# Convolution mixer, routed experts, cross attention and ternary squared-ReLU MLP layers

A Trainium2 kernel in raw Bass, and a series of changes to it. Each change is traced through the code, then its result is given.

The kernel sorts steps by `TIMES` into one `SCHEDULE`, and each compute engine walks that list and runs its own part of each step. Results of the tensor engine go through eight PSUM banks, where `filled` semaphores announce a finished product and `drained` semaphores announce that a reader is done. The last layers run over five units of the batch: `turn_1` splits the normalised rows into a high part (scalar copy) and a low part (vector `residue`), `hidden` multiplies by `fc_t`, and `out` multiplies the squared, split activations by `proj_t`. Units 0 to 2 share `hid_t` and `x1t`. Units 3 and 4 use `hid_late` and `x1t_late`, which overlay the bytes of `w_split` and are written only after the last `up` product of the experts.

## The inputs

The reference program's inputs, by name, type and shape:

~~~text
x: float32 [8, 128, 256]
ctx_2048: float32 [8, 128, 256]
mask_BxS2_bk0: bool [8, 128]
g_xattn: float32 [2]
g_ffn: float32 [2]
L0_xattn_ssm_kernel: float32 [16, 256]
L0_xattn_D: float32 [16]
L0_ffn_gate_w: float32 [64, 256]
L0_ffn_mask_up_w: float32 [8, 256, 8]
L0_ffn_gate_proj_w: float32 [8, 176, 256]
L0_ffn_up_proj_w: float32 [8, 176, 256]
L0_ffn_down_proj_w: float32 [8, 256, 176]
L0_ffn_inv_map: int32 [8, 8]
L1_ffn_w_fc: float32 [640, 256]
L1_ffn_w_proj: float32 [256, 640]
~~~

## The kernel

This version passes the check below. Parts that the changes do not touch are left out, as marked.

~~~python
import numpy as np
import concourse.bass as bass
from concourse import mybir
F32, F32R, I32, U8 = mybir.dt.float32, mybir.dt.float32r, mybir.dt.int32, mybir.dt.uint8
ALU, ACT, AXX = mybir.AluOpType, mybir.ActivationFunctionType, mybir.AxisListType.X
P = 128
B, L = 8, 256
HEADS, HD = 16, 8
Q = 4
RQ = 2
RUNITS = B // RQ
NE, NG, GS = 64, 8, 8
NI = 176
GI = NG * NI
TILES = GI // P
CW = 2 * NI
NCH = GI // CW
NJ = 640
JT = NJ // P
TAPS = 5
YW = TAPS * HD
NKV = 3
KV_BY_DVE = [(0, 0)]
NPROD = 4
EXT = HD + TAPS - 1
ROWS = HD + 1
KPAD = 384
EPS = 1e-5
PART_TILES = [range(0, 4), range(4, 8), range(8, 11)]
NPART = len(PART_TILES)
WORDS = {"gate": 0, "up": 1}
TERNARY = ["fc", "proj"]
TOE_LOADS = [range(0, 2), range(2, 4), range(4, 8), range(8, 12), range(12, 16)]
UNITS = [range(0, 2), range(2, 4), range(4, 6), range(6, 7), range(7, 8)]
LATE_UNIT = 3
RING_LOADS = ["gate0", "gate1", "gate2", "up0", "up1", "up2", "down0", "down1"]
RING_LAST = {"gate0": ("turn_w", "gate", 1), "gate1": ("turn_w", "gate", 3), "gate2": ("turn_w", "gate", 5),
             "up0": ("turn_w", "up", 1), "up1": ("turn_w", "up", 3), "up2": ("turn_w", "up", 5),
             "down0": ("turn_down", 5), "down1": ("turn_down", 5)}
WARMS = [12, 0, 0]
KEEPS = [2, 1, 4, 2, 3, 1]
TIMES = {
    "weights": [-4492, -4480, -2066, -2061, -1755, -1687, -1214, -1195, -1096, -839, -794, -638, -627, -618, -618,
        -567, -486, -486, -257, -162, -82, 29, 186, 323, 323, 327, 449],
    "lows": [-592, -531, -399, -362, -190, -145, -58, -15],
    "consts": [-942],
    "onehot": [-23],
    "mu": [-1909, -1909],
    "mix1": [-1652, -1258, -340, -51, -5, -5],
    "kv0": [-4713, -3031, -2795, -1719, -1529],
    "conv0": [-5088, -4774, -4707, -4685, -4391, -2180, -2099, -1983, -1621, -1609, -1299, -1282, -1138, -1078,
        -950, -737],
    "gather0": [-2997, -2342, -1641, -1322, -1109, -1029, -471, -366],
    "att0": [-318, -20],
    "kv1": [-602, -122, 76, 140, 216, 236, 441, 511],
    "conv1": [107, 117, 142, 207, 282, 317, 320, 354, 412, 451, 451, 524, 532, 552, 597, 600],
    "gather1": [320, 407, 504, 518, 567, 598, 603, 627],
    "att1": [639, 658],
    "mask": [798],
    "ternary": [756, 782, 782, 843, 873, 892, 916, 928, 928, 933, 965, 989, 1050, 1093],
    "chunks": [429, 450, 589, 612, 627, 696, 741, 761, 793, 802, 828, 910, 910, 924, 965, 977, 991, 1087, 1138, 1172, 1363, 1370, 1486, 1643],
    "turns": [573, 613, 638, 704, 757, 766, 794, 818, 848, 909, 910, 925, 954, 968, 1037, 1093, 1109, 1138, 1259, 1365, 1383, 1525, 1626, 1745],
    "downs": [656, 782, 876, 928, 1038, 1143, 1446, 1797],
    "keeps": [143, 143, 153, 196, 260, 2008],
    "router0": [-257, -6, 43, 134, 146, 210, 265, 314, 381],
    "router1": [6, 395, 508, 525, 558, 617, 638, 644, 688],
    "router2": [655, 661, 696, 749, 761, 782, 814, 851, 889],
    "router3": [694, 711, 750, 902, 923, 937, 965, 971, 1038],
    "unit0": [787, 792, 812, 830, 920, 925, 934, 945, 970, 1097, 1122, 1161, 1229],
    "unit1": [940, 967, 995, 1048, 1069, 1104, 1111, 1139, 1162, 1280, 1280, 1442, 1610],
    "unit2": [1148, 1150, 1182, 1210, 1346, 1381, 1419, 1445, 1506, 1740, 1903, 1977, 2075],
    "unit3": [1565, 1606, 1706, 1782, 1807, 1926, 1995, 2000, 2133, 2695, 3479, 3479, 4138],
    "unit4": [1802, 1901, 1931, 1990, 2123, 2435, 2684, 3396, 3887, 4758, 4822, 5023, 5037],
    "low0": [1097, 1122, 1161],
    "low1": [1280, 1280, 1442],
    "low2": [1740, 1903, 1977],
    "low3": [2695, 3479, 3479],
    "low4": [4758, 4822, 5023],
}
def columns_of_part(c):
    return slice(P * PART_TILES[c].start, P * PART_TILES[c].stop)
def cut(c, size):
    cols = columns_of_part(c)
    edges = [cols.start] + [k for k in range(size, GI, size) if cols.start < k < cols.stop] + [cols.stop]
    return [(a // size, slice(a, b), slice(a - cols.start, b - cols.start)) for a, b in zip(edges, edges[1:])]
def make_schedule():
    def conv(half):
        return [[("conv", half, h)] + [("fold", half, h // 2)] * (h % 2) for h in range(HEADS)]
    def one_by_one(steps):
        return [[step] for step in steps]
    def router(r):
        return one_by_one((kind, "moe", r) if kind in ("stat", "norm") else (kind, r) for kind in (
            "stat", "norm", "turn_x", "logits", "top", "turn_top", "flat", "soft", "turn_soft"))
    def layer1(u):
        return one_by_one([("stat", "cross", u), ("norm", "cross", u), ("turn_0", u), ("scores", u), ("turn_p", u),
                           ("read", u), ("stat", "mlp", u), ("norm", "mlp", u), ("turn_1", u), ("hidden", u, 0),
                           ("hidden", u, 1), ("hidden", u, 2), ("out", u)])
    groups = HEADS // 2
    chains = {
# ... lines 100 to 128 left out
    for name, pieces in chains.items():
        timed += [(t, len(timed) + k, piece) for k, (t, piece) in enumerate(zip(TIMES[name], pieces, strict=True))]
        assert TIMES[name] == sorted(TIMES[name])
    start = [("warm", WARMS[0]), ("stat", "mix", 0), ("turn_ctx", 0, 0), ("turn_ctx", 0, 1), ("norm", "mix", 0),
             ("kv", 0, 0), ("warm", WARMS[1]), ("turn_q", 0, 0), ("turn_q", 0, 1), ("kv", 0, 1), ("warm", WARMS[2]), ("kv", 0, 2)]
    return start + [step for _, _, piece in sorted(timed) for step in piece]
def check_order(schedule):
    at = {step: i for i, step in enumerate(schedule)}
    for r in range(RUNITS):
        for b in range(r * RQ, (r + 1) * RQ):
            assert at["flat", r] < at["chunk", b, 0]
    for b in range(B):
        for c in range(NPART):
            assert at["chunk", b, c] < at["turn_a", b, c]
        assert at["turn_a", b, NPART - 1] < at["down", b]
    for u, bs in enumerate(UNITS):
        assert at["down", bs[-1]] < at["stat", "cross", u]
        if u:
            for kind in ("turn_0", "scores", "turn_p", "read", "turn_1", "out"):
                assert at[kind, u - 1] < at[kind, u]
            if u < LATE_UNIT:
                assert at["out", u - 1] < at["hidden", u, 0]
            else:
                assert at["hidden", u - 1, 2] < at["hidden", u, 0] and at["hid_lo", u - 1, 2] < at["hid_lo", u, 0]
                assert at["chunk", B - 1, NPART - 1] < at["turn_1", u]
        for jp in range(3):
            assert at["hidden", u, jp] < at["hid_lo", u, jp] < at["out", u]
            assert jp < 2 or at["hid_lo", u, jp - 2] < at["hidden", u, jp]
    assert at["mu_hi",] < at["mu_lo",] < at["mask_up", "gate", 0]
    assert at["consts",] < at["turn_att", 0, 0] and at["onehot",] < at["turn_top", 0]
    assert at["mask",] < at["scores", 0]
    for w in ("gate", "up"):
        for c in range(NCH):
            assert at["mask_up", w, c] < at["mask_lo", w, c] < at["turn_x", 0]
    assert at["tern_sum", "proj"] < at["out", 0]
    for half in range(2):
        assert at["gather", half, HEADS // 2 - 1] < at["turn_att", half, 0]
        for r in range(half * Q // RQ, (half + 1) * Q // RQ):
            assert at["turn_att", half, r % (Q // RQ)] < at["stat", "moe", r]
        for h in range(HEADS):
            assert at["conv", half, h] < at["gather", half, h // 2]
            if half or h >= 2 * NKV:
                assert at["kv", half, h // 2] < at["conv", half, h]
    assert at["conv", 0, HEADS - 1] < at["conv", 1, 0] and at["conv", 1, HEADS - 1] < at["stat", "moe", 2]
SCHEDULE = make_schedule()
check_order(SCHEDULE)
# ... lines 175 to 186 left out
    def free_one(choice, n):
        while choice[n % len(choice)] in held.values():
            n += 1
        return n
    def use(key, bank, reads):
        uses[key] = (bank, n_use[bank], n_read[bank], reads)
        n_use[bank] += 1
        n_read[bank] += reads
# ... lines 195 to 232 left out
USES = plan_psum()
NORMS = [s[1:] for s in SCHEDULE if s[0] == "stat"]
# ... lines 235 to 238 left out
def batches_of(which, k):
    if which == "mix":
        return range(k * Q, (k + 1) * Q)
    return range(k * RQ, (k + 1) * RQ) if which == "moe" else UNITS[k]
def columns_of(r):
    half, i = divmod(r * RQ, Q)
    return half, slice(i * P, (i + RQ) * P)
def rows_normed(which, k):
    return sum(len(batches_of(*m)) for m in NORMS[:NORMS.index((which, k)) + 1] if by_scalar(*m) == by_scalar(which, k))
def by_scalar(which, k):
    return which == "moe" and k > 0
def scalar_norms(n):
    return sum(by_scalar(*m) for m in NORMS[:n])
def scaled_late(which):
    return which in ("cross", "mlp")
HIDDEN = [(u, j) for _, u, j in (s for s in SCHEDULE if s[0] == "hidden")]
def build(nc, x, ctx_rows, mask, g_xattn, g_ffn, kernel_rev, skip, gate_w, mask_up_w, gate_p, up_p, down_p, inv_map,
          w_fc, w_proj, out):
    at = [((nc.sbuf_base + 31) // 32) * 32]
    def region(size):
        start = at[0]
        at[0] += -(-size // 32) * 32
        assert at[0] <= nc.sbuf_usable_end, at[0] - nc.sbuf_usable_end
        return start
    def sb(name, shape, dt=F32, offset=None):
        size = int(np.prod(shape[1:])) * (1 if dt == U8 else 4)
        return nc.alloc_sbuf_tensor_at(name, shape, dt, offset=region(size) if offset is None else offset)
    x_res = sb("x_res", [P, B, L])
    ctx = sb("ctx", [P, B, L])
    ctx_ext = sb("ctx_ext", [P, 2, HEADS, 2, Q, EXT])
    split_at = region(4 * 8 * GI)
    w_split = sb("w_split", [P, 2, 2, 2, GI], F32R, split_at)
    d_split = sb("d_split", [P, TILES, 2, L], F32R)
    m_stack = sb("m_stack", [P, 2, GI], F32R)
    fc_at = region(4 * 2 * NJ)
    fc_t = sb("fc_t", [P, 2, NJ], F32R, fc_at)
    proj_at = region(4 * JT * L)
    proj_t = sb("proj_t", [P, JT, L], F32R, proj_at)
    def router_rows(r, start):
        return (sb(f"rt{r}", [P, 4, RQ * NE], F32, start), sb(f"top_t{r}", [NE, RQ * P], F32, start + 16 * RQ * NE))
    assert 4 * (4 * RQ * NE + RQ * P) <= 4 * 2 * NJ <= 4 * JT * L
    router_mem = [router_rows(0, fc_at), router_rows(1, proj_at)]
    xt_at = region(4 * 2 * 2 * 512)
    xt = [sb("xt0", [P, 2, 2, 512], F32R, xt_at)]
    half_m = sb("half_m", [P, 2, CW], F32R, xt_at)
    soft_at = region(4 * 2 * 512)
    soft_t = [sb("soft_t0", [P, 2, 512], F32R, soft_at)]
    mu4 = sb("mu4", [P, 2, 4, 4 * 32], F32R, soft_at)
    mix_mat = sb("mix_mat", [P, P], F32R)
    ring_at = region(4 * TILES * 2 * P)
    a_t = sb("a_t", [P, TILES, 2, P], F32R, ring_at)
    a_at = region(4 * GI)
# ... lines 291 to 298 left out
    xn1 = sb("xn1", [P, 2, L])
    mixer_at = at[0]
    toe = sb("toe", [P, HEADS, 256])
    q_ext = sb("q_ext", [P, HEADS, 2 * Q, EXT])
    kv = sb("kv", [P, NKV, 4 * Q, TAPS, HD])
    prod = sb("prod", [P, NPROD, 2 * Q, ROWS, HD])
    fold_at = region(4 * 2 * 4 * Q * 4 * HD)
    fold = sb("fold", [P, 2, 4 * Q, HD, 4], F32, fold_at)
    lags = sb("lags", [HEADS, KPAD], F32, fold_at)
    lag_rows = nc.dram_tensor("lag_rows", (HEADS, KPAD), F32).ap()
    att = sb("att", [P, 2 * Q, HEADS, HD])
    mixer_end = at[0]
    at[0] = mixer_at
    xt.append(sb("xt1", [P, 2, 2, 512], F32R))
    soft_t.append(sb("soft_t1", [P, 2, 512], F32R))
    hid_at = region(4 * JT * 4 * P)
    hid_t = sb("hid_t", [P, JT, 2, 2 * P], F32R, hid_at)
    tern_w = sb("tern_w", [P, 2, 2 * NJ], F32, hid_at)
    x1t = sb("x1t", [P, 2, 2, 2 * P], F32R)
    hid_late = [sb(f"hid_late{k}", [P, JT, 2, P], F32R, split_at + 4 * JT * 2 * P * k) for k in range(2)]
    x1t_late = [sb(f"x1t_late{k}", [P, 2, 2, P], F32R, split_at + 4 * JT * 4 * P + 4 * 4 * P * k) for k in range(2)]
    hid_of = [hid_t, hid_t, hid_t] + hid_late
    x1t_of = [x1t, x1t, x1t] + x1t_late
    qt = sb("qt", [P, 2, 2 * P])
    neg = sb("neg", [P, B * P])
    s_att = sb("s_att", [P, 2, P])
    tern_tmp = sb("tern_tmp", [P, NJ])
    pt = sb("pt", [P, 2 * P])
    relu_at = region(4 * 4 * 512)
    relu = sb("relu", [P, 2, 512], F32, relu_at)
    hsq = sb("hsq", [P, 2, 512], F32, relu_at + 4 * 2 * 512)
    router_mem += [router_rows(r, relu_at + (r - 2) * 4 * (4 * RQ * NE + RQ * P)) for r in (2, 3)]
    rts, top_t = zip(*router_mem)
    assert at[0] <= mixer_end, at[0] - mixer_end
    at[0] = mixer_end
    mask_words = sb("mask_words", [P, B * P // 4], I32)
    mask_sb = mask_words[:, :].bitcast(U8)
# ... lines 336 to 338 left out
    router_t = sb("router_t", [P, 2, 2, NE], F32R)
    mu = sb("mu", [P, 2, NE])
    onehot = sb("onehot", [NE, NE])
    inv_i = sb("inv_i", [NE, NE], I32)
# ... lines 343 to 369 left out
    banks = [nc.alloc_psum_tensor(f"bank{k}", [P, 512], F32) for k in range(8)]
    filled = [nc.alloc_semaphore(f"filled{k}") for k in range(8)]
    drained = [nc.alloc_semaphore(f"drained{k}") for k in range(8)]
# ... lines 373 to 401 left out
    mu_wide = mu[:, :, :].rearrange("p t (a c) -> p (t a) c", c=32).unsqueeze(2).broadcast_to([P, 4, 2, 32])
    def mu_blocks(part, low):
        return mu4[:, part, :, :].rearrange("p b (k two c) -> p b k two c", two=2, c=32)[:, :, :, low, :]
    def psum(key):
        return banks[USES[key][0]]
    def claim(eng, key):
        bank, _, before, _ = USES[key]
        if before:
            eng.wait_ge(drained[bank], before)
    def fill(ins, key):
        ins.then_inc(filled[USES[key][0]], 1)
    def wait_filled(eng, key):
        bank, n, _, _ = USES[key]
        eng.wait_ge(filled[bank], n + 1)
    def wait_drained(eng, key, reads=None):
        bank, _, before, n = USES[key]
        eng.wait_ge(drained[bank], before + (n if reads is None else reads))
    def drain(ins, key):
        ins.then_inc(drained[USES[key][0]], 1)
    def group_no(half, g):
        return half * (HEADS // 2) + g
    def view(t, offset, dims):
        whole = t[:]
        return bass.AP(whole.tensor, whole.offset + offset, [list(whole.ap[0])] + [list(d) for d in dims])
    def updates_of_x(eng, which, k):
        if which == "mix":
            eng.wait_ge(x_loaded[1] if k else x_begun, 16)
        elif which == "moe":
            half, p = divmod(k, Q // RQ)
            wait_drained(eng, ("turn_att", half, p))
        elif which == "cross":
            for b in batches_of(which, k):
                wait_drained(eng, ("down", b))
        else:
            wait_drained(eng, ("read", k))
    def wait_normed(eng, which, k):
        eng.wait_ge(scaled if by_scalar(which, k) else normed, rows_normed(which, k))
    def turned(eng, which, k):
        if which == "mix":
            for t in range(2):
                wait_filled(eng, ("turn_q", k, t))
        else:
            wait_filled(eng, ("turn_0" if which == "cross" else "turn_1", k))
    def extended(step):
        kind, half, t = step
        src = psum(step)[:, :].rearrange("p (q h i) -> p q h i", q=Q, h=HEADS)
        dst = (ctx_ext[:, half, :, t, :, :] if kind == "turn_ctx" else
               q_ext[:, :, t * Q:(t + 1) * Q, :]).rearrange("p h q e -> p q h e")
        return [(dst[:, :, :, d0:d0 + n], src[:, :, :, s0:s0 + n]) for d0, s0, n in ((0, 0, HD), (HD, 0, EXT - HD))]
    def make_kv(eng, half, g):
        n = group_no(half, g)
        if n >= NKV:
            hf, gg = divmod(n - NKV, HEADS // 2)
            for h in (2 * gg, 2 * gg + 1):
                wait_filled(eng, ("conv", hf, h))
        base = (half * HEADS + 2 * g) * 2 * Q * EXT
        return eng.tensor_tensor(kv[:, n % NKV], view(ctx_ext, base, [[EXT, 4 * Q], [0, TAPS], [1, HD]]),
                                 view(ctx_ext, base, [[EXT, 4 * Q], [1, TAPS], [1, HD]]), ALU.mult)
    def mixer_free(eng):
        eng.wait_ge(gathered, HEADS)
        for h in (HEADS - 2, HEADS - 1):
            wait_filled(eng, ("conv", 1, h))
        for p in range(2):
            wait_filled(eng, ("turn_att", 1, p))
    block = nc.Block()
    with block:
        @block.sync
        def _(sp):
            def rows_of(src, half):
                return src[half * Q:(half + 1) * Q].rearrange("b p l -> p b l")
            def ring_load(n):
                name = RING_LOADS[n]
                if n >= 3:
                    wait_filled(sp, RING_LAST[RING_LOADS[n - 3]])
                slot = ring[n % 3]
                if name[:-1] in ("gate", "up"):
                    src = (gate_p if name[0] == "g" else up_p).rearrange("g i h -> (g i) h")
                    r0 = 4 * int(name[-1])
                    n_t = min(4, TILES - r0)
                    src = src[r0 * P:(r0 + n_t) * P, :].rearrange("(r p) h -> p r h", p=P)
                    dst = slot[:, 0:n_t * L].rearrange("p (r h) -> p r h", h=L)
                else:
                    kt = int(name[-1])
                    src = down_p[:, kt * P:(kt + 1) * P, :].rearrange("g h i -> h g i")
                    dst = slot[:, :].rearrange("p (g i) -> p g i", i=NI)
                sp.dma_start(dst, src).then_inc(ring_loaded[n % 3], 16)
            sp.dma_start(x_res[:, 0:2, :], x[0:2].rearrange("b p l -> p b l")).then_inc(x_begun, 16)
            sp.dma_start(x_res[:, 2:Q, :], x[2:Q].rearrange("b p l -> p b l")).then_inc(x_loaded[0], 16)
            sp.dma_start(ctx[:, 0:Q, :], rows_of(ctx_rows, 0)).then_inc(ctx_loaded[0], 16)
            sp.wait_ge(lags_stored, 16)
            for k, hs in enumerate(TOE_LOADS):
                src = bass.AP(lag_rows.tensor, hs.start * KPAD, [[1, P], [KPAD, len(hs)], [1, 256]])
                sp.dma_start(toe[:, hs.start:hs.stop, :], src).then_inc(toe_loaded[k], 16)
                if k in (1, 2):
                    ring_load(k - 1)
            ring_load(2)
            sp.dma_start(gates[:, 0:2], g_xattn.partition_broadcast(P)).then_inc(small_loaded, 16)
            sp.dma_start(gates[:, 2:4], g_ffn.partition_broadcast(P)).then_inc(small_loaded, 16)
            sp.dma_start(inv_i[:, :], inv_map.rearrange("a b -> (a b)").partition_broadcast(NE)).then_inc(small_loaded, 16)
            ring_load(3)
            ring_load(4)
            sp.dma_start(ctx[:, Q:B, :], rows_of(ctx_rows, 1)).then_inc(ctx_loaded[1], 16)
            ring_load(5)
            sp.dma_start(x_res[:, Q:B, :], rows_of(x, 1)).then_inc(x_loaded[1], 16)
            for n in range(6, len(RING_LOADS)):
                ring_load(n)
            sp.dma_start(mask_words[:, :], mask.rearrange("b m -> (b m)").partition_broadcast(P)).then_inc(mask_loaded, 16)
            mixer_free(sp)
            sp.dma_start(tern_w[:, 0].rearrange("p (r h) -> p r h", h=L),
                         w_fc.rearrange("(r p) h -> p r h", p=P)).then_inc(tern_loaded[0], 16)
            sp.dma_start(tern_w[:, 1].rearrange("p (r j) -> p r j", j=NJ),
                         w_proj.rearrange("(r p) j -> p r j", p=P)).then_inc(tern_loaded[1], 16)
            for u, bs in enumerate(UNITS):
                wait_drained(sp, ("out", u))
                sp.dma_start(out[bs.start:bs.stop].rearrange("b p l -> p b l"),
                             x_res[:, bs.start:bs.stop, :]).then_inc(stored, 16)
            sp.wait_ge(stored, 16 * len(UNITS))
        SMALL = 16 * 4
        @block.tensor
        def _(pe):
            def split_product(dst, lhs, rhs, start, stop):
                for i, (a, b) in enumerate(((0, 0), (1, 0), (0, 1))):
                    last = pe.matmul(dst, lhs(a), rhs(b), start=start and i == 0, stop=stop and i == 2)
                return last
            def turn(key, pieces, waits=()):
                claim(pe, key)
                for k, (piece, rows, cols) in enumerate(pieces):
                    last = pe.transpose(psum(key)[0:cols, k * rows:(k + 1) * rows], piece, ident[0:rows, 0:rows])
                fill(last, key)
            pe.wait_ge(consts_made, 2)
            for step in SCHEDULE:
# ... lines 533 to 553 left out
                elif kind in ("turn_0", "turn_1"):
                    u = step[1]
                    wait_normed(pe, "cross" if kind == "turn_0" else "mlp", u)
                    turn(step, [(xn1[:, k, t * P:(t + 1) * P], P, P) for t in range(2) for k in range(len(UNITS[u]))])
                elif kind == "conv":
# ... lines 559 to 567 left out
                    def pairs(t):
                        return kv[:, g % NKV, (2 * (h % 2) + t) * Q:(2 * (h % 2) + t + 1) * Q].rearrange(
                            "p q d j -> p q (d j)")
# ... lines 571 to 693 left out
                elif kind == "turn_a":
                    _, b, c = step
                    wait_drained(pe, ("up", b, c))
                    turn(step, [(act[:, r * P:(r + 1) * P], P, P) for r in PART_TILES[c]])
                elif kind == "down":
# ... lines 699 to 740 left out
                elif kind == "hidden":
                    _, u, jp = step
                    if u == 0 and jp == 0:
                        for p in range(3):
                            wait_drained(pe, ("turn_fc", p))
                    claim(pe, step)
                    n = P * len(UNITS[u])
                    for part in range(2):
                        wait_drained(pe, ("turn_1", u), part + 1)
                        for i, j in enumerate(range(2 * jp, min(2 * jp + 2, JT))):
                            for kt in range(2):
                                last = pe.matmul(psum(step)[:, i * n:(i + 1) * n],
                                                 fc_t[:, kt, j * P:(j + 1) * P], x1t_of[u][:, part, kt, 0:n],
                                                 start=part + i + kt == 0,
                                                 stop=part + kt == 2 and 2 * jp + i == min(2 * jp + 1, JT - 1))
                    fill(last, step)
                elif kind == "out":
                    u = step[1]
                    if u == 0:
                        for k in range(3):
                            wait_drained(pe, ("turn_proj", k))
                    claim(pe, step)
                    for k in range(len(UNITS[u])):
                        for j in range(JT):
                            if k == 0 and j % 2 == 0:
                                pe.wait_ge(hid_lo, 3 * u + j // 2 + 1)
                            for part in range(2):
                                last = pe.matmul(psum(step)[:, k * L:(k + 1) * L],
                                                 hid_of[u][:, j, part, k * P:(k + 1) * P],
                                                 proj_t[:, j, :], start=j + part == 0, stop=j + part == JT)
                    fill(last, step)
        @block.scalar
        def _(act_e):
            def copy(dst, src):
                return act_e.activation(dst, src, ACT.Copy)
            act_e.dma_start(skip_sb[:, :], skip.unsqueeze(1)).then_inc(lags_loaded, 16)
            act_e.dma_start(lags[:, :], kernel_rev).then_inc(lags_loaded, 16)
            act_e.wait_ge(consts_made, 1)
            copy(esum[:, 0, 0:1], ones[:, 0:1])
            act_e.wait_ge(lags_made, 1)
            act_e.dma_start(lag_rows, lags[:, :]).then_inc(lags_stored, 16)
            for step in SCHEDULE:
                kind = step[0]
                if kind == "consts":
                    act_e.wait_ge(small_loaded, SMALL)
                    act_e.activation(tg[:, :], gates[:, :], ACT.Tanh).then_inc(tanh_done, 1)
                elif kind == "mu_hi":
                    act_e.wait_ge(mu_loaded, 32)
                    for part in range(2):
                        copy(mu_blocks(part, 0), mu_wide).then_inc(mu4_made, 1)
                elif kind == "norm" and by_scalar(*step[1:]):
                    _, which, k = step
# ... lines 793 to 869 left out
                elif kind == "turn_x":
# ... lines 871 to 877 left out
                    wait_filled(act_e, step)
                    drain(copy(xt[half][:, :, 0, cols], psum(step)[:, :].rearrange("p (t n) -> p t n", t=2)), step)
                elif kind == "turn_0":
                    u = step[1]
                    wait_filled(act_e, step)
                    if u:
                        wait_filled(act_e, ("scores", u - 1))
                    n = P * len(UNITS[u])
                    drain(copy(qt[:, :, 0:n], psum(step)[:, 0:2 * n].rearrange("p (t n) -> p t n", t=2)), step)
                elif kind == "turn_1":
                    u = step[1]
                    wait_filled(act_e, step)
                    if u:
                        wait_filled(act_e, ("up", B - 1, NPART - 1) if u >= LATE_UNIT else ("hidden", u - 1, 2))
                    n = P * len(UNITS[u])
                    drain(copy(x1t_of[u][:, 0, :, 0:n], psum(step)[:, 0:2 * n].rearrange("p (t n) -> p t n", t=2)), step)
                elif kind == "top":
                    r = step[1]
                    act_e.wait_ge(shifted, r + 1)
                    act_e.activation(rts[r][:, 0, :], rts[r][:, 0, :], ACT.Exp).then_inc(router_exp, 1)
                elif kind == "turn_top":
                    r = step[1]
                    wait_filled(act_e, step)
                    drain(copy(top_t[r][:, :], psum(step)[0:NE, 0:RQ * P]), step)
                elif kind == "soft":
                    r = step[1]
                    act_e.wait_ge(soft_shifted, r + 1)
                    act_e.activation(rts[r][:, 1, :], rts[r][:, 1, :], ACT.Exp).then_inc(soft_exp, 1)
                elif kind == "turn_soft":
                    r = step[1]
                    half, cols = columns_of(r)
                    wait_filled(act_e, step)
                    drain(copy(soft_t[half][:, :, cols], psum(step)[:, :].rearrange("p (g n) -> p g n", g=2)), step)
                elif kind == "chunk":
                    _, b, c = step
                    n = b * NPART + c
# ... lines 914 to 917 left out
                    if n >= 2:
                        wait_drained(act_e, ("up", (n - 2) // NPART, (n - 2) % NPART))
                    drain(act_e.activation(silu[:, n % 2, 0:w_cols], psum(("gate", b, c))[:, 0:w_cols], ACT.Silu), ("gate", b, c))
                elif kind == "turn_a":
# ... lines 922 to 934 left out
                elif kind == "turn_p":
# ... lines 936 to 939 left out
                    n = P * len(UNITS[u])
                    drain(copy(pt[:, 0:n], psum(step)[:, 0:n]), step)
                elif kind == "hidden":
                    _, u, jp = step
                    n = HIDDEN.index((u, jp))
                    rows = P * len(UNITS[u])
                    j0, nj = 2 * jp, min(2, JT - 2 * jp)
                    wait_filled(act_e, step)
                    if n == 0:
                        wait_filled(act_e, ("flat", RUNITS - 1))
                        act_e.wait_ge(soft_made, RUNITS)
                    if n >= 2:
                        act_e.wait_ge(hid_sq, n - 1)
                    drain(act_e.activation(relu[:, n % 2, 0:nj * rows], psum(step)[:, 0:nj * rows], ACT.Relu), step)
                    wait_drained(act_e, step)
                    if jp == 0:
                        wait_filled(act_e, ("up", B - 1, NPART - 1) if u >= LATE_UNIT else ("out", u - 1) if u else
                                    ("turn_proj", 2))
                    act_e.activation(hid_of[u][:, j0:j0 + nj, 0, 0:rows], relu[:, n % 2, 0:nj * rows].rearrange(
                        "p (j c) -> p j c", c=rows), ACT.Square).then_inc(hid_hi, 1)
        @block.vector
        def _(dve):
            own = [0]
            def mine(ins):
                own[0] += 1
                ins.then_inc(dve_own, 1)
                dve.wait_ge(dve_own, own[0])
            def residue(dst, key, src, hi, reads=1):
                wait_drained(dve, key, reads)
                drain(dve.tensor_tensor(dst, src, hi.bitcast(F32), ALU.subtract), key)
            dve.wait_ge(consts_made, 4)
            mine(dve.tensor_scalar(pidx[:, 1:2], pidx[:, 0:1], 3, 3, ALU.logical_shift_right, ALU.bitwise_and))
# ... lines 972 to 975 left out
            pairs = [t[:, :].rearrange("p (n k c) -> p n k c", n=2, c=32) for t in (mix_mat, ident)]
            dve.tensor_tensor(pairs[0], pairs[1][:, :, ::-1, :], pairs[1], ALU.subtract).then_inc(mix_made, 1)
            for step in SCHEDULE:
                kind = step[0]
                if kind == "onehot":
                    dve.wait_ge(small_loaded, SMALL)
                    mine(dve.tensor_scalar(inv_i[:, :], inv_i[:, :], NE - 1, NE - 1, ALU.bitwise_and, ALU.bitwise_and))
                    mine(dve.tensor_copy(inv_f[:, :], inv_i[:, :]))
                    dve.tensor_scalar(onehot[:, :], inv_f[:, :], pidx_f[0:NE, 0:1], None, ALU.is_equal).then_inc(onehot_made, 1)
                elif kind == "mu_lo":
                    dve.wait_ge(mu4_made, 2)
                    dve.tensor_tensor(mu_blocks(0, 1), mu_wide, mu_blocks(0, 0).bitcast(F32), ALU.subtract).then_inc(mu4_made, 1)
                elif kind == "stat":
                    _, which, k = step
# ... lines 990 to 1010 left out
                elif kind == "norm" and not by_scalar(*step[1:]):
# ... lines 1012 to 1027 left out
                    if scaled_late(which):
                        for i, b in enumerate(batches_of(which, k)):
                            dve.tensor_scalar(xn1[:, i, :], x_res[:, b, :], mv[:, n % 2, i, 0:1], None,
                                              ALU.subtract).then_inc(normed, 1)
                        continue
                    for i, b in enumerate(batches_of(which, k)):
# ... lines 1034 to 1122 left out
                elif kind == "tern_sign":
                    _, name, part = step
                    k = TERNARY.index(name)
                    w = tern_w[:, k, part * NJ:(part + 1) * NJ]
                    dve.wait_ge(tern_low, 2 * k + part + 1)
                    dve.scalar_tensor_tensor(out=w, in0=w, scalar=tern[:, k, 2:3], in1=tern_tmp[:, :], op0=ALU.is_gt,
                                             op1=ALU.subtract).then_inc(tern_made, 1)
                elif kind == "mask":
                    dve.wait_ge(mask_loaded, 16)
                    mixer_free(dve)
                    mine(dve.tensor_reduce(valid[:, 0, :], mask_sb.rearrange("p (b m) -> p b m", b=B), AXX, ALU.max))
                    dve.tensor_scalar(valid[:, 1, :], valid[:, 0, :], tg[:, 1:2], None, ALU.mult).then_inc(valid_made, 1)
                    mine(dve.tensor_scalar(neg[:, :], mask_sb, -1.0, 1e30, ALU.add, ALU.mult))
                elif kind == "turn_x":
                    half, cols = columns_of(step[1])
                    residue(xt[half][:, :, 1, cols], step, psum(step)[:, :].rearrange("p (t n) -> p t n", t=2),
                            xt[half][:, :, 0, cols])
                elif kind == "turn_1":
                    n = P * len(UNITS[step[1]])
                    residue(x1t_of[step[1]][:, 1, :, 0:n], step, psum(step)[:, 0:2 * n].rearrange("p (t n) -> p t n", t=2),
                            x1t_of[step[1]][:, 0, :, 0:n])
                elif kind == "logits":
                    r = step[1]
                    if r == Q // RQ:
                        mixer_free(dve)
                    wait_filled(dve, step)
                    z = psum(step)[:, 0:RQ * 2 * NE].rearrange("p (q a e) -> p q e a", q=RQ, a=2)
                    r0 = rts[r][:, 0, :].rearrange("p (q e) -> p q e", q=RQ)
                    r1 = rts[r][:, 1, :].rearrange("p (q e) -> p q e", q=RQ)
                    drain(dve.tensor_reduce(r1, z, AXX, ALU.add), step)
# ... lines 1153 to 1156 left out
                elif kind == "top":
# ... lines 1158 to 1168 left out
                    mine(last)
                    dve.tensor_tensor(v[3], v[1], v[2], ALU.subtract).then_inc(chosen, 1)
                elif kind == "flat":
                    r = step[1]
# ... lines 1173 to 1185 left out
                    dve.tensor_tensor(v1, v2, gmax[:, 0, 0:RQ * NG].unsqueeze(2).broadcast_to([P, RQ * NG, GS]),
                                      ALU.subtract).then_inc(soft_shifted, 1)
                elif kind == "soft":
                    r = step[1]
# ... lines 1190 to 1201 left out
                    dve.tensor_tensor(parts[:, :, 2:4, :].bitcast(F32R), src, parts[:, :, 0:2, :],
                                      ALU.subtract).then_inc(soft_made, 1)
                elif kind == "chunk":
                    _, b, c = step
                    n = b * NPART + c
                    wait_drained(dve, ("gate", b, c))
                    wait_filled(dve, ("up", b, c))
                    if n == 0:
                        wait_filled(dve, ("turn_down", 5))
# ... lines 1211 to 1253 left out
                elif kind == "hidden":
                    _, u, jp = step
                    n = HIDDEN.index((u, jp))
                    rows = P * len(UNITS[u])
                    w = min(2, JT - 2 * jp) * rows
                    wait_drained(dve, step)
                    if n == 0:
                        wait_filled(dve, ("flat", RUNITS - 1))
                        dve.wait_ge(soft_made, RUNITS)
                    if n >= 2:
                        dve.wait_ge(hid_lo, n - 1)
                    dve.tensor_tensor(hsq[:, n % 2, 0:w], relu[:, n % 2, 0:w], relu[:, n % 2, 0:w],
                                      ALU.mult).then_inc(hid_sq, 1)
                elif kind == "hid_lo":
                    _, u, jp = step
                    n = HIDDEN.index((u, jp))
                    rows = P * len(UNITS[u])
                    j0, nj = 2 * jp, min(2, JT - 2 * jp)
                    dve.wait_ge(hid_hi, n + 1)
                    dve.wait_ge(hid_sq, n + 1)
                    dve.tensor_tensor(hid_of[u][:, j0:j0 + nj, 1, 0:rows],
                                      hsq[:, n % 2, 0:nj * rows].rearrange("p (j c) -> p j c", c=rows),
                                      hid_of[u][:, j0:j0 + nj, 0, 0:rows].bitcast(F32), ALU.subtract).then_inc(hid_lo, 1)
                elif kind == "out":
                    u = step[1]
                    wait_filled(dve, step)
                    dve.wait_ge(gain_made, u + 1)
                    for k, b in enumerate(UNITS[u]):
                        drain(dve.scalar_tensor_tensor(out=x_res[:, b, :], in0=psum(step)[:, k * L:(k + 1) * L],
                                                       scalar=gain[:, u, k:k + 1], in1=x_res[:, b, :], op0=ALU.mult,
                                                       op1=ALU.add), step)
        @block.gpsimd
        def _(pool):
# ... lines 1287 to 1299 left out
            for step in SCHEDULE:
                kind = step[0]
                if kind == "stat":
# ... lines 1303 to 1312 left out
                    if scaled_late(which):
                        pool.tensor_tensor(late[:, int(which == "mlp"), k, 0:rows], ve[:, n % 2, 0:rows],
                                           (minus1 if which == "mlp" else mhalf)[:, 0:rows], ALU.pow).then_inc(rstd_done, 1)
                    else:
                        users = [m for m in NORMS[n % 2:n:2] if not scaled_late(m[0])]
# ... lines 1318 to 1325 left out
                elif kind == "tern_sign":
# ... lines 1327 to 1329 left out
                    if k or part:
                        pool.wait_ge(tern_made, 2 * k + part)
                    pool.tensor_scalar(tern_tmp[:, :], tern_w[:, k, part * NJ:(part + 1) * NJ], tern[:, k, 3:4], None,
                                       ALU.is_lt).then_inc(tern_low, 1)
# ... lines 1334 to 1373 left out
def kernel(**inputs):
# ... lines 1375 to 1387 left out
    args = {n: nc.dram_tensor(f"in_{n}", v.shape, mybir.dt.from_np(v.dtype), kind="ExternalInput").ap()
            for n, v in arrays.items()}
    out = nc.dram_tensor("out_x", (B, P, L), F32, kind="ExternalOutput").ap()
# ... lines 1391 to 1394 left out
~~~

## The check

Each version is built for the chip and then run in the instruction-level simulator with its race detector on. The run must end, and the outputs must be finite and agree with the reference within bounds. A version can fail by a data race (a PSUM bank conflict among them), a semaphore race, a deadlock, NaN or inf, wrong values, a read of memory that it has not written, or a refusal by the build. The simulator fills memory that was never written with NaN and refuses most reads of bytes that still belong to an earlier tile.

## Change 1, to the kernel above

~~~diff
--- before.py
+++ after.py
@@ -32,7 +32,6 @@
 TERNARY = ["fc", "proj"]
 TOE_LOADS = [range(0, 2), range(2, 4), range(4, 8), range(8, 12), range(12, 16)]
 UNITS = [range(0, 2), range(2, 4), range(4, 6), range(6, 7), range(7, 8)]
-LATE_UNIT = 3
 RING_LOADS = ["gate0", "gate1", "gate2", "up0", "up1", "up2", "down0", "down1"]
 RING_LAST = {"gate0": ("turn_w", "gate", 1), "gate1": ("turn_w", "gate", 3), "gate2": ("turn_w", "gate", 5),
              "up0": ("turn_w", "up", 1), "up1": ("turn_w", "up", 3), "up2": ("turn_w", "up", 5),
@@ -146,11 +145,7 @@
         if u:
             for kind in ("turn_0", "scores", "turn_p", "read", "turn_1", "out"):
                 assert at[kind, u - 1] < at[kind, u]
-            if u < LATE_UNIT:
-                assert at["out", u - 1] < at["hidden", u, 0]
-            else:
-                assert at["hidden", u - 1, 2] < at["hidden", u, 0] and at["hid_lo", u - 1, 2] < at["hid_lo", u, 0]
-                assert at["chunk", B - 1, NPART - 1] < at["turn_1", u]
+            assert at["out", u - 1] < at["hidden", u, 0]
         for jp in range(3):
             assert at["hidden", u, jp] < at["hid_lo", u, jp] < at["out", u]
             assert jp < 2 or at["hid_lo", u, jp - 2] < at["hidden", u, jp]
@@ -315,10 +310,6 @@
     hid_t = sb("hid_t", [P, JT, 2, 2 * P], F32R, hid_at)
     tern_w = sb("tern_w", [P, 2, 2 * NJ], F32, hid_at)
     x1t = sb("x1t", [P, 2, 2, 2 * P], F32R)
-    hid_late = [sb(f"hid_late{k}", [P, JT, 2, P], F32R, split_at + 4 * JT * 2 * P * k) for k in range(2)]
-    x1t_late = [sb(f"x1t_late{k}", [P, 2, 2, P], F32R, split_at + 4 * JT * 4 * P + 4 * 4 * P * k) for k in range(2)]
-    hid_of = [hid_t, hid_t, hid_t] + hid_late
-    x1t_of = [x1t, x1t, x1t] + x1t_late
     qt = sb("qt", [P, 2, 2 * P])
     neg = sb("neg", [P, B * P])
     s_att = sb("s_att", [P, 2, P])
@@ -750,7 +741,7 @@
                         for i, j in enumerate(range(2 * jp, min(2 * jp + 2, JT))):
                             for kt in range(2):
                                 last = pe.matmul(psum(step)[:, i * n:(i + 1) * n],
-                                                 fc_t[:, kt, j * P:(j + 1) * P], x1t_of[u][:, part, kt, 0:n],
+                                                 fc_t[:, kt, j * P:(j + 1) * P], x1t[:, part, kt, 0:n],
                                                  start=part + i + kt == 0,
                                                  stop=part + kt == 2 and 2 * jp + i == min(2 * jp + 1, JT - 1))
                     fill(last, step)
@@ -766,7 +757,7 @@
                                 pe.wait_ge(hid_lo, 3 * u + j // 2 + 1)
                             for part in range(2):
                                 last = pe.matmul(psum(step)[:, k * L:(k + 1) * L],
-                                                 hid_of[u][:, j, part, k * P:(k + 1) * P],
+                                                 hid_t[:, j, part, k * P:(k + 1) * P],
                                                  proj_t[:, j, :], start=j + part == 0, stop=j + part == JT)
                     fill(last, step)
         @block.scalar
@@ -888,9 +879,9 @@
                     u = step[1]
                     wait_filled(act_e, step)
                     if u:
-                        wait_filled(act_e, ("up", B - 1, NPART - 1) if u >= LATE_UNIT else ("hidden", u - 1, 2))
+                        wait_filled(act_e, ("hidden", u - 1, 2))
                     n = P * len(UNITS[u])
-                    drain(copy(x1t_of[u][:, 0, :, 0:n], psum(step)[:, 0:2 * n].rearrange("p (t n) -> p t n", t=2)), step)
+                    drain(copy(x1t[:, 0, :, 0:n], psum(step)[:, 0:2 * n].rearrange("p (t n) -> p t n", t=2)), step)
                 elif kind == "top":
                     r = step[1]
                     act_e.wait_ge(shifted, r + 1)
@@ -953,9 +944,8 @@
                     drain(act_e.activation(relu[:, n % 2, 0:nj * rows], psum(step)[:, 0:nj * rows], ACT.Relu), step)
                     wait_drained(act_e, step)
                     if jp == 0:
-                        wait_filled(act_e, ("up", B - 1, NPART - 1) if u >= LATE_UNIT else ("out", u - 1) if u else
-                                    ("turn_proj", 2))
-                    act_e.activation(hid_of[u][:, j0:j0 + nj, 0, 0:rows], relu[:, n % 2, 0:nj * rows].rearrange(
+                        wait_filled(act_e, ("out", u - 1) if u else ("turn_proj", 2))
+                    act_e.activation(hid_t[:, j0:j0 + nj, 0, 0:rows], relu[:, n % 2, 0:nj * rows].rearrange(
                         "p (j c) -> p j c", c=rows), ACT.Square).then_inc(hid_hi, 1)
         @block.vector
         def _(dve):
@@ -1139,8 +1129,8 @@
                             xt[half][:, :, 0, cols])
                 elif kind == "turn_1":
                     n = P * len(UNITS[step[1]])
-                    residue(x1t_of[step[1]][:, 1, :, 0:n], step, psum(step)[:, 0:2 * n].rearrange("p (t n) -> p t n", t=2),
-                            x1t_of[step[1]][:, 0, :, 0:n])
+                    residue(x1t[:, 1, :, 0:n], step, psum(step)[:, 0:2 * n].rearrange("p (t n) -> p t n", t=2),
+                            x1t[:, 0, :, 0:n])
                 elif kind == "logits":
                     r = step[1]
                     if r == Q // RQ:
@@ -1271,9 +1261,9 @@
                     j0, nj = 2 * jp, min(2, JT - 2 * jp)
                     dve.wait_ge(hid_hi, n + 1)
                     dve.wait_ge(hid_sq, n + 1)
-                    dve.tensor_tensor(hid_of[u][:, j0:j0 + nj, 1, 0:rows],
+                    dve.tensor_tensor(hid_t[:, j0:j0 + nj, 1, 0:rows],
                                       hsq[:, n % 2, 0:nj * rows].rearrange("p (j c) -> p j c", c=rows),
-                                      hid_of[u][:, j0:j0 + nj, 0, 0:rows].bitcast(F32), ALU.subtract).then_inc(hid_lo, 1)
+                                      hid_t[:, j0:j0 + nj, 0, 0:rows].bitcast(F32), ALU.subtract).then_inc(hid_lo, 1)
                 elif kind == "out":
                     u = step[1]
                     wait_filled(dve, step)
~~~

The change removes `LATE_UNIT`, `hid_late` and `x1t_late`, so that all five units use `hid_t` and `x1t`, with the waits and order assertions of the early units. Two things are to be checked: whether the waits on `("hidden", u - 1, 2)` and `("out", u - 1)` cover every earlier reader of `x1t` and `hid_t`, and whether `SCHEDULE` places `("out", u - 1)` before `("hidden", u, 0)` for every unit.

`x1t[:, 0]` is written by the scalar copy, and `x1t[:, 1]` by `residue`, which waits for that copy's drain. The copy waits for `("hidden", u - 1, 2)`. The Trainium skill's page "TensorE: Matmul & The Clock Gate" says that matmuls complete in program order, so this fill follows all `hidden` reads of unit `u - 1`. Those matmuls waited for both drains of `turn_1`, so the vector read is over too. `hid_t` is read by `hid_lo` and `out`. `out` of unit `u - 1` waits until `hid_lo` counts `3 * u` in all, and the first Square of unit `u` waits for its fill. The low half follows `hid_hi`. Every earlier reader is covered.

The thirteenth entries of `unit0` to `unit3`, their `out`, are 1229, 1610, 2075 and 4138. The tenth entries of `unit1` to `unit4`, their `("hidden", u, 0)`, are 1280, 1740, 2695 and 4758, so each assertion holds. `turn_1` at 1162, 1506, 2133 and 3887 follows the awaited `hidden` at 1161, 1442, 1977 and 3479. Neither of these waits points forward in the list.

Verdict: it passes the check.

Result: the version passed the check.

## Change 2, to the kernel above

~~~diff
--- before.py
+++ after.py
@@ -37,45 +37,46 @@
 RING_LAST = {"gate0": ("turn_w", "gate", 1), "gate1": ("turn_w", "gate", 3), "gate2": ("turn_w", "gate", 5),
              "up0": ("turn_w", "up", 1), "up1": ("turn_w", "up", 3), "up2": ("turn_w", "up", 5),
              "down0": ("turn_down", 5), "down1": ("turn_down", 5)}
-WARMS = [12, 0, 0]
+WARMS = [12, 0, 7]
 KEEPS = [2, 1, 4, 2, 3, 1]
 TIMES = {
-    "weights": [-4492, -4480, -2066, -2061, -1755, -1687, -1214, -1195, -1096, -839, -794, -638, -627, -618, -618,
-        -567, -486, -486, -257, -162, -82, 29, 186, 323, 323, 327, 449],
-    "lows": [-592, -531, -399, -362, -190, -145, -58, -15],
-    "consts": [-942],
-    "onehot": [-23],
-    "mu": [-1909, -1909],
-    "mix1": [-1652, -1258, -340, -51, -5, -5],
-    "kv0": [-4713, -3031, -2795, -1719, -1529],
-    "conv0": [-5088, -4774, -4707, -4685, -4391, -2180, -2099, -1983, -1621, -1609, -1299, -1282, -1138, -1078,
-        -950, -737],
-    "gather0": [-2997, -2342, -1641, -1322, -1109, -1029, -471, -366],
-    "att0": [-318, -20],
-    "kv1": [-602, -122, 76, 140, 216, 236, 441, 511],
-    "conv1": [107, 117, 142, 207, 282, 317, 320, 354, 412, 451, 451, 524, 532, 552, 597, 600],
-    "gather1": [320, 407, 504, 518, 567, 598, 603, 627],
-    "att1": [639, 658],
-    "mask": [798],
-    "ternary": [756, 782, 782, 843, 873, 892, 916, 928, 928, 933, 965, 989, 1050, 1093],
-    "chunks": [429, 450, 589, 612, 627, 696, 741, 761, 793, 802, 828, 910, 910, 924, 965, 977, 991, 1087, 1138, 1172, 1363, 1370, 1486, 1643],
-    "turns": [573, 613, 638, 704, 757, 766, 794, 818, 848, 909, 910, 925, 954, 968, 1037, 1093, 1109, 1138, 1259, 1365, 1383, 1525, 1626, 1745],
-    "downs": [656, 782, 876, 928, 1038, 1143, 1446, 1797],
-    "keeps": [143, 143, 153, 196, 260, 2008],
-    "router0": [-257, -6, 43, 134, 146, 210, 265, 314, 381],
-    "router1": [6, 395, 508, 525, 558, 617, 638, 644, 688],
-    "router2": [655, 661, 696, 749, 761, 782, 814, 851, 889],
-    "router3": [694, 711, 750, 902, 923, 937, 965, 971, 1038],
-    "unit0": [787, 792, 812, 830, 920, 925, 934, 945, 970, 1097, 1122, 1161, 1229],
-    "unit1": [940, 967, 995, 1048, 1069, 1104, 1111, 1139, 1162, 1280, 1280, 1442, 1610],
-    "unit2": [1148, 1150, 1182, 1210, 1346, 1381, 1419, 1445, 1506, 1740, 1903, 1977, 2075],
-    "unit3": [1565, 1606, 1706, 1782, 1807, 1926, 1995, 2000, 2133, 2695, 3479, 3479, 4138],
-    "unit4": [1802, 1901, 1931, 1990, 2123, 2435, 2684, 3396, 3887, 4758, 4822, 5023, 5037],
-    "low0": [1097, 1122, 1161],
-    "low1": [1280, 1280, 1442],
-    "low2": [1740, 1903, 1977],
-    "low3": [2695, 3479, 3479],
-    "low4": [4758, 4822, 5023],
+    "weights": [17, 23, 24, 32, 36, 46, 47, 48, 50, 51, 60, 62, 63, 64, 65, 72, 76, 77, 83, 88, 91, 102, 122, 123,
+        125, 126, 138],
+    "lows": [69, 70, 78, 80, 85, 87, 97, 99],
+    "consts": [33],
+    "onehot": [110],
+    "mu": [40, 41],
+    "mix1": [54, 55, 71, 81, 90, 94],
+    "kv0": [13, 21, 27, 34, 37],
+    "conv0": [12, 14, 16, 18, 20, 25, 28, 29, 35, 38, 42, 43, 53, 57, 59, 67],
+    "gather0": [22, 31, 45, 49, 61, 66, 73, 79],
+    "att0": [84, 86],
+    "kv1": [52, 56, 95, 96, 108, 109, 135, 136],
+    "conv1": [98, 100, 104, 113, 115, 116, 121, 127, 129, 132, 141, 142, 146, 147, 155, 156],
+    "gather1": [124, 131, 134, 145, 152, 153, 158, 161],
+    "att1": [165, 166],
+    "mask": [190],
+    "ternary": [173, 174, 179, 188, 206, 208, 219, 220, 221, 223, 229, 234, 239, 241],
+    "chunks": [137, 140, 151, 160, 163, 175, 176, 181, 191, 193, 198, 207, 211, 218, 228, 231, 236, 245, 246, 265,
+        267, 271, 273, 288],
+    "turns": [149, 154, 164, 170, 178, 182, 186, 192, 194, 203, 210, 216, 227, 232, 237, 243, 248, 252, 262, 268,
+        274, 283, 289, 292],
+    "downs": [169, 185, 202, 222, 240, 259, 280, 298],
+    "keeps": [74, 75, 82, 107, 111, 330],
+    "router0": [89, 93, 103, 105, 112, 118, 119, 120, 130],
+    "router1": [92, 106, 139, 144, 150, 159, 162, 167, 171],
+    "router2": [168, 172, 180, 183, 184, 189, 199, 201, 205],
+    "router3": [177, 187, 196, 215, 217, 226, 233, 235, 244],
+    "unit0": [195, 197, 200, 204, 209, 212, 213, 214, 230, 249, 250, 257, 261],
+    "unit1": [224, 225, 238, 242, 247, 253, 254, 255, 260, 269, 277, 285, 291],
+    "unit2": [263, 264, 266, 270, 272, 276, 278, 279, 284, 293, 295, 302, 309],
+    "unit3": [281, 282, 290, 296, 299, 303, 307, 308, 311, 314, 317, 318, 322],
+    "unit4": [300, 301, 304, 306, 310, 312, 313, 316, 321, 323, 325, 327, 329],
+    "low0": [251, 256, 258],
+    "low1": [275, 286, 287],
+    "low2": [294, 297, 305],
+    "low3": [315, 319, 320],
+    "low4": [324, 326, 328],
 }
 def columns_of_part(c):
     return slice(P * PART_TILES[c].start, P * PART_TILES[c].stop)
@@ -1139,8 +1140,8 @@
                             xt[half][:, :, 0, cols])
                 elif kind == "turn_1":
                     n = P * len(UNITS[step[1]])
-                    residue(x1t_of[step[1]][:, 1, :, 0:n], step, psum(step)[:, 0:2 * n].rearrange("p (t n) -> p t n", t=2),
-                            x1t_of[step[1]][:, 0, :, 0:n])
+                    residue(x1t_of[u][:, 1, :, 0:n], step, psum(step)[:, 0:2 * n].rearrange("p (t n) -> p t n", t=2),
+                            x1t_of[u][:, 0, :, 0:n])
                 elif kind == "logits":
                     r = step[1]
                     if r == Q // RQ:
~~~

The change renumbers `TIMES`, sets the third entry of `WARMS` to 7, and indexes `x1t_of` by `u` in the vector engine's `turn_1` branch. Two things are to be checked: whether the new `TIMES` and `WARMS` give a `SCHEDULE` that satisfies `check_order` and every engine's waits, and whether `u` equals `step[1]` whenever that branch calls `residue`.

`make_schedule` sorts the steps by time, and `WARMS[2]` is the argument of one `warm` step in `start`. `out` of units 0 and 1, at 261 and 291, precedes the next unit's first `hidden`, at 269 and 293. For the late units the third `hidden` before the next unit's first is 302 against 314 and 318 against 323, and `hid_lo` gives 305 against 315 and 320 against 324. The last chunk, 288, precedes `turn_1` at 311 and 321. These orders satisfy what `check_order` asks of the units' buffers.

In the `turn_1` branch `u` keeps the value of an earlier vector step. Step 309 is `out` of unit 2, whose branch runs `u = step[1]`. The one step before 311, `turn_1` of unit 3, is 310, which belongs to unit 4, so nothing binds 3 there. With 2, `x1t_of[u]` is `x1t`: `residue` writes `x1t[:, 1]` and still makes the second drain.

`("hidden", 3, 0)` passes `wait_drained(pe, ("turn_1", u), part + 1)` and reads `x1t_late0[:, 1]`, bytes 11264 to 12288 from `split_at`. They were last written as `w_split`.

Verdict: it reads memory that it has not written, or goes out of bounds.

Result: the version read memory that it had not written, or went out of bounds.

~~~text
RuntimeError: Attempt to read data for sbuf tensor x1t_late0_89 (id: 46) accessed memory that's potentially conflicting with
  - w_split_52 (line 266, 
~~~

## Change 3, to the kernel above

~~~diff
--- before.py
+++ after.py
@@ -37,45 +37,46 @@
 RING_LAST = {"gate0": ("turn_w", "gate", 1), "gate1": ("turn_w", "gate", 3), "gate2": ("turn_w", "gate", 5),
              "up0": ("turn_w", "up", 1), "up1": ("turn_w", "up", 3), "up2": ("turn_w", "up", 5),
              "down0": ("turn_down", 5), "down1": ("turn_down", 5)}
-WARMS = [12, 0, 0]
+WARMS = [12, 0, 7]
 KEEPS = [2, 1, 4, 2, 3, 1]
 TIMES = {
-    "weights": [-4492, -4480, -2066, -2061, -1755, -1687, -1214, -1195, -1096, -839, -794, -638, -627, -618, -618,
-        -567, -486, -486, -257, -162, -82, 29, 186, 323, 323, 327, 449],
-    "lows": [-592, -531, -399, -362, -190, -145, -58, -15],
-    "consts": [-942],
-    "onehot": [-23],
-    "mu": [-1909, -1909],
-    "mix1": [-1652, -1258, -340, -51, -5, -5],
-    "kv0": [-4713, -3031, -2795, -1719, -1529],
-    "conv0": [-5088, -4774, -4707, -4685, -4391, -2180, -2099, -1983, -1621, -1609, -1299, -1282, -1138, -1078,
-        -950, -737],
-    "gather0": [-2997, -2342, -1641, -1322, -1109, -1029, -471, -366],
-    "att0": [-318, -20],
-    "kv1": [-602, -122, 76, 140, 216, 236, 441, 511],
-    "conv1": [107, 117, 142, 207, 282, 317, 320, 354, 412, 451, 451, 524, 532, 552, 597, 600],
-    "gather1": [320, 407, 504, 518, 567, 598, 603, 627],
-    "att1": [639, 658],
-    "mask": [798],
-    "ternary": [756, 782, 782, 843, 873, 892, 916, 928, 928, 933, 965, 989, 1050, 1093],
-    "chunks": [429, 450, 589, 612, 627, 696, 741, 761, 793, 802, 828, 910, 910, 924, 965, 977, 991, 1087, 1138, 1172, 1363, 1370, 1486, 1643],
-    "turns": [573, 613, 638, 704, 757, 766, 794, 818, 848, 909, 910, 925, 954, 968, 1037, 1093, 1109, 1138, 1259, 1365, 1383, 1525, 1626, 1745],
-    "downs": [656, 782, 876, 928, 1038, 1143, 1446, 1797],
-    "keeps": [143, 143, 153, 196, 260, 2008],
-    "router0": [-257, -6, 43, 134, 146, 210, 265, 314, 381],
-    "router1": [6, 395, 508, 525, 558, 617, 638, 644, 688],
-    "router2": [655, 661, 696, 749, 761, 782, 814, 851, 889],
-    "router3": [694, 711, 750, 902, 923, 937, 965, 971, 1038],
-    "unit0": [787, 792, 812, 830, 920, 925, 934, 945, 970, 1097, 1122, 1161, 1229],
-    "unit1": [940, 967, 995, 1048, 1069, 1104, 1111, 1139, 1162, 1280, 1280, 1442, 1610],
-    "unit2": [1148, 1150, 1182, 1210, 1346, 1381, 1419, 1445, 1506, 1740, 1903, 1977, 2075],
-    "unit3": [1565, 1606, 1706, 1782, 1807, 1926, 1995, 2000, 2133, 2695, 3479, 3479, 4138],
-    "unit4": [1802, 1901, 1931, 1990, 2123, 2435, 2684, 3396, 3887, 4758, 4822, 5023, 5037],
-    "low0": [1097, 1122, 1161],
-    "low1": [1280, 1280, 1442],
-    "low2": [1740, 1903, 1977],
-    "low3": [2695, 3479, 3479],
-    "low4": [4758, 4822, 5023],
+    "weights": [17, 23, 24, 32, 36, 46, 47, 48, 50, 51, 60, 62, 63, 64, 65, 72, 76, 77, 83, 88, 91, 102, 122, 123,
+        125, 126, 138],
+    "lows": [69, 70, 78, 80, 85, 87, 97, 99],
+    "consts": [33],
+    "onehot": [110],
+    "mu": [40, 41],
+    "mix1": [54, 55, 71, 81, 90, 94],
+    "kv0": [13, 21, 27, 34, 37],
+    "conv0": [12, 14, 16, 18, 20, 25, 28, 29, 35, 38, 42, 43, 53, 57, 59, 67],
+    "gather0": [22, 31, 45, 49, 61, 66, 73, 79],
+    "att0": [84, 86],
+    "kv1": [52, 56, 95, 96, 108, 109, 135, 136],
+    "conv1": [98, 100, 104, 113, 115, 116, 121, 127, 129, 132, 141, 142, 146, 147, 155, 156],
+    "gather1": [124, 131, 134, 145, 152, 153, 158, 161],
+    "att1": [165, 166],
+    "mask": [190],
+    "ternary": [173, 174, 179, 188, 206, 208, 219, 220, 221, 223, 229, 234, 239, 241],
+    "chunks": [137, 140, 151, 160, 163, 175, 176, 181, 191, 193, 198, 207, 211, 218, 228, 231, 236, 245, 246, 265,
+        267, 271, 273, 288],
+    "turns": [149, 154, 164, 170, 178, 182, 186, 192, 194, 203, 210, 216, 227, 232, 237, 243, 248, 252, 262, 268,
+        274, 283, 289, 292],
+    "downs": [169, 185, 202, 222, 240, 259, 280, 298],
+    "keeps": [74, 75, 82, 107, 111, 330],
+    "router0": [89, 93, 103, 105, 112, 118, 119, 120, 130],
+    "router1": [92, 106, 139, 144, 150, 159, 162, 167, 171],
+    "router2": [168, 172, 180, 183, 184, 189, 199, 201, 205],
+    "router3": [177, 187, 196, 215, 217, 226, 233, 235, 244],
+    "unit0": [195, 197, 200, 204, 209, 212, 213, 214, 230, 249, 250, 257, 261],
+    "unit1": [224, 225, 238, 242, 247, 253, 254, 255, 260, 269, 277, 285, 291],
+    "unit2": [263, 264, 266, 270, 272, 276, 278, 279, 284, 293, 295, 302, 309],
+    "unit3": [281, 282, 290, 296, 299, 303, 307, 308, 311, 314, 317, 318, 322],
+    "unit4": [300, 301, 304, 306, 310, 312, 313, 316, 321, 323, 325, 327, 329],
+    "low0": [251, 256, 258],
+    "low1": [275, 286, 287],
+    "low2": [294, 297, 305],
+    "low3": [315, 319, 320],
+    "low4": [324, 326, 328],
 }
 def columns_of_part(c):
     return slice(P * PART_TILES[c].start, P * PART_TILES[c].stop)
@@ -953,9 +954,8 @@
                     drain(act_e.activation(relu[:, n % 2, 0:nj * rows], psum(step)[:, 0:nj * rows], ACT.Relu), step)
                     wait_drained(act_e, step)
                     if jp == 0:
-                        wait_filled(act_e, ("up", B - 1, NPART - 1) if u >= LATE_UNIT else ("out", u - 1) if u else
-                                    ("turn_proj", 2))
-                    act_e.activation(hid_of[u][:, j0:j0 + nj, 0, 0:rows], relu[:, n % 2, 0:nj * rows].rearrange(
+                        wait_filled(act_e, ("out", u - 1) if u else ("turn_proj", 2))
+                    act_e.activation(hid_t[:, j0:j0 + nj, 0, 0:rows], relu[:, n % 2, 0:nj * rows].rearrange(
                         "p (j c) -> p j c", c=rows), ACT.Square).then_inc(hid_hi, 1)
         @block.vector
         def _(dve):
~~~

The change renumbers `TIMES`, sets the third entry of `WARMS` to 7, and makes the scalar engine's Square write `hid_t` after `("out", u - 1)` in every later unit. Two things are to be checked: whether the buffer that Square writes is the one that `hid_lo` and `out` read for each `u`, and whether the new `SCHEDULE` places `("out", u - 1)` before `("hidden", u, 0)`.

`hid_of` is `[hid_t, hid_t, hid_t] + hid_late`. For units 0 to 2 Square, `hid_lo` and `out` therefore share `hid_t`. For unit 3 Square now writes `hid_t[:, 0:2, 0, 0:128]` and increments `hid_hi`, while `hid_lo` and `out` still name `hid_of[3]`, the first late buffer. `HIDDEN.index((3, 0))` is 9, so the vector engine waits for `hid_hi` and `hid_sq` to reach 10. Both do: Square raises `hid_hi` whichever buffer it fills, and the vector engine's own multiply raises `hid_sq`.

`hid_lo` then subtracts `hid_of[u][:, j0:j0 + nj, 0, 0:rows]`. That buffer starts at `split_at` and takes 5120 bytes, inside the 45056 bytes of `w_split`, and Square was the only writer of its high half. The operand is old weight bytes, never written as this tensor. `out` would read the same high half, but it waits for `hid_lo` first.

The second place holds: `out` of units 0 to 3 stands at 261, 291, 309 and 322, before the next first `hidden` at 269, 293, 314 and 323. The added wait ends, and the engines arrive at the bad read.

Verdict: it reads memory that it has not written, or goes out of bounds.

Result: the version read memory that it had not written, or went out of bounds.

~~~text
RuntimeError: Attempt to read data for sbuf tensor hid_late0_87 (id: 44) accessed memory that's potentially conflicting with
  - w_split_52 (line 266, 
~~~
